# A change to a kernel

A Trainium2 kernel in raw Bass. Each change is traced through the code before it is run; then its result is given, and at the end why.

## The inputs

The reference program's inputs, by name, type and shape:

~~~text
L0_attn_x: float32 [4, 512, 256]
L0_attn_w_qa: float32 [256, 192]
L0_attn_q_norm_w: float32 [192]
L0_attn_w_qb: float32 [192, 3072]
L0_attn_w_kva: float32 [256, 128]
L0_attn_kv_norm_w: float32 [64]
L0_attn_w_kvb: float32 [64, 4096]
L0_attn_w_o: float32 [2048, 256]
L0_ffn_gate_w: float32 [64, 256]
L0_ffn_experts_w1: float32 [64, 176, 256]
L0_ffn_experts_w2: float32 [64, 256, 176]
L0_ffn_shared_gate_up: float32 [704, 256]
L0_ffn_shared_down: float32 [256, 352]
L1_attn_in_proj_w: float32 [1160, 256]
L1_attn_conv_w: float32 [512, 1, 4]
L1_attn_conv_b: float32 [512]
L1_attn_out_proj_w: float32 [256, 512]
L1_attn_A_log: float32 [8]
L1_attn_D_skip: float32 [512]
L1_attn_dt_bias: float32 [8]
L1_ffn_gate_w: float32 [704, 256]
L1_ffn_up_w: float32 [704, 256]
L1_ffn_down_w: float32 [256, 704]
L1_ffn_gate_s: float32 [704]
L1_ffn_up_s: float32 [704]
L1_ffn_down_s: float32 [256]
~~~

## The kernel

This version passes the check below. Parts that the changes do not touch are left out, as marked.

~~~python
import math
from contextlib import ExitStack
import numpy as np
import concourse.bass as bass
from concourse import mybir
F32 = mybir.dt.float32
BF16 = mybir.dt.bfloat16
ALU = mybir.AluOpType
ACT = mybir.ActivationFunctionType
AX = mybir.AxisListType
P = 128
BATCH, SEQ, DIM = 4, 512, 256
TOKENS = BATCH * SEQ
TILES = TOKENS // P
TB = SEQ // P
KC = DIM // P
HEADS, DN, DR, DV = 16, 128, 64, 128
QL, KVL = 192, 64
QL2 = QL - P
QE = KVL + DR
HG = 4
GROUPS = HEADS // HG
EXPERTS, EI, TOPK = 64, 176, 6
EA, EB = P, EI - P
ROWS = 2 * P
MAX_TILES = TOKENS * TOPK // ROWS + EXPERTS
LOOP_TILES = 8
# ... lines 28 to 30 left out
UPPER = EXPERTS * SPAN
# ... lines 32 to 44 left out
N_MARKS = TOKENS // ROWS + MAX_TILES // LOOP_TILES
def build(nc, a, out):
    ctx = ExitStack()
    with ctx:
        def sb(name, shape, dt=F32):
            return ctx.enter_context(nc.sbuf_tensor(name, shape, dt))
        def sem(name):
# ... lines 52 to 66 stand in the diff
        partition = tables[:, o:o + 1]
        full = tables[:, o + 1:o + TOKENS // ROWS]
# ... lines 69 to 74 stand in the diff
        mv = sb("mv", [P, TILES, 2])
        rstd = sb("rstd", [P, TILES])
        rvar = sb("rvar", [P, TILES])
        w_a = sb("w_a", [P, KC, 3 * P])
        qn1 = sb("qn1", [P, 1])
        qn2 = sb("qn2", [QL2, 1])
        kvn = sb("kvn", [KVL, 1])
# ... lines 82 to 96 left out
        r2 = sb("r2", [P, 14336])
# ... lines 98 to 101 left out
        zeros = gath1[:].rearrange("p k c -> p (k c)")[:, 0:4 * DIM]
# ... lines 103 to 109 left out
        def carve(arena, at, shape, parts=P):
            n = int(np.prod(shape))
            ap = arena[0:parts, at:at + n]
            if len(shape) == 2:
                ap = ap.rearrange("p (a b) -> p a b", a=shape[0])
            if len(shape) == 3:
                ap = ap.rearrange("p (a b c) -> p a b c", a=shape[0], b=shape[1])
            return ap, at + n
# ... lines 118 to 128 left out
        QT0, e = carve(r1, e, (HG, SEQ))
        QT1, e = carve(r1, e, (HG, SEQ))
        QT = (QT0, QT1)
# ... lines 132 to 134 left out
        wl1, e = carve(r2, 0, (HEADS, KVL))
        wl2, e = carve(r2, e, (GROUPS, P))
        wr1, e = carve(r2, e, (HEADS, DR))
        wr2, e = carve(r2, e, (HEADS, DR))
        cq1, e = carve(r2, e, (SEQ,))
        cq2, e = carve(r2, e, (SEQ,))
        KT, e = carve(r2, e, (SEQ,))
        V, e = carve(r2, e, (TB, KVL))
        prob, e = carve(r2, e, (4, SEQ))
        sq, e = carve(r2, e, (3, SEQ))
# ... lines 145 to 153 stand in the diff
        taken, _ = carve(scratch, 0, (TB, EXPERTS))
        taken_pad, e = carve(scratch, e, (TB, EXPERTS + 2))
        xn1_first, _ = carve(r2, 13312, (TB // 2, DIM))
# ... lines 157 to 161 left out
        before, e = carve(scratch, e, (TB + 1, EXPERTS))
# ... lines 163 to 216 left out
        bank = [ctx.enter_context(nc.psum_tensor(f"bank{i}", [P, 512], F32)) for i in range(8)]
        passed = dict.fromkeys(("act", "dve", "pe", "pool"), sem("passed"))
        loads = {k: sem(f"load_{k}") for k in ("first", "x", "tables", "prep", "w_o", "ffn0", "mamba", "ffn1", "out")}
        def hold(eng, who, s, value):
            eng.wait_ge(s, value).then_inc(passed[who], 1)
        block = ctx.enter_context(nc.Block())
        n_load = {}
        def load(eng, key, dst, src):
            eng.dma_start(dst, src).then_inc(loads[key], 16)
# ... lines 226 to 265 left out
        def loaded(eng, key):
            eng.wait_ge(loads[key], total_loads[key])
        total_loads = {"first": 96, "x": 16, "tables": 64, "prep": 32, "w_o": 16, "ffn0": 80, "mamba": 112, "ffn1": 112}
        class Norm:
            def __init__(self, name, at, banks, done=None):
                self.done = done or {k: sem(f"{name}_{k}") for k in ("stat", "root", "xn", "tr", "row")}
# ... lines 272 to 278 left out
        def norm_variance(dve, N, b):
# ... lines 280 to 284 left out
            nc.vector.tensor_scalar(N.var, N.mv[:, :, 1], LN_EPS, None, ALU.add).then_inc(N.done["stat"], 1)
            dve.wait_ge(N.done["stat"], done + TB + 1)
            nc.vector.reciprocal(N.var, N.var).then_inc(N.done["stat"], 1)
        def norm_root(act, N, b):
            act.wait_ge(N.done["stat"], NORM_STEPS * (b + 1))
            nc.scalar.activation(N.rstd, N.var, ACT.Sqrt).then_inc(N.done["root"], 1)
        def norm_apply(dve, N, b, to):
            dve.wait_ge(N.done["root"], b + 1)
# ... lines 293 to 295 left out
        def norm_tensor(pe, N, b, of, k, at=None):
# ... lines 297 to 301 left out
        def norm_evacuate(eng, copy, N, b, k, at=None, row="row"):
            at = N.banks[k] if at is None else at
            eng.wait_ge(N.done["tr"], KC * b + k + 1)
            copy(xnT[:, k, row_tokens(b)], bank[at][:]).then_inc(N.done[row], 1)
# ... lines 306 to 312 left out
        def norm_variance_half(dve, N, b, h):
# ... lines 314 to 319 left out
            nc.vector.tensor_scalar(N.var[:, t], N.mv[:, t, 1], LN_EPS, None, ALU.add).then_inc(N.done["stat"], 1)
            dve.wait_ge(N.done["stat"], done + TB // 2 + 1)
            nc.vector.reciprocal(N.var[:, t], N.var[:, t]).then_inc(N.done["stat"], 1)
        def norm_root_half(act, N, b, h):
            t = slice(HALVES[h][0], HALVES[h][-1] + 1)
            act.wait_ge(N.done["stat"], NORM_STEPS * b + (TB + 2) * (h + 1))
            nc.scalar.activation(N.rstd[:, t], N.var[:, t], ACT.Sqrt).then_inc(N.done["root"], 1)
        def norm_apply_half(dve, N, b, h, to):
            dve.wait_ge(N.done["root"], b + h + 1)
# ... lines 329 to 345 left out
        prep_w = sem("prep_w")
        consts = sem("consts")
        prep_out = sem("prep_out")
        def prep_queries(pe):
            loaded(pe, "prep")
# ... lines 351 to 360 stand in the diff
        VO_BANKS = (4, 5, 2, 3)
        def prep_values(pe):
            loaded(pe, "w_o")
            pe.wait_ge(A["kr"], 1)
            pe.wait_ge(A["v"], 1)
            for m, at in enumerate(VO_BANKS):
# ... lines 367 to 371 left out
                last.then_inc(prep_w, 1)
        def prep_queries_out(act):
            act.wait_ge(prep_w, 1)
            for m in range(2):
                nc.scalar.copy(wl1[:, 8 * m:8 * m + 8, :], bank[4 + m][:].rearrange("p (h c) -> p h c", h=8))\
                    .then_inc(prep_out, 1)
            nc.scalar.copy(wl2, bank[6][:].rearrange("p (g c) -> p g c", g=GROUPS)).then_inc(prep_out, 1)
        def prep_values_out(act):
            for m, at in enumerate(VO_BANKS):
                act.wait_ge(prep_w, m + 2)
# ... lines 382 to 389 stand in the diff
        NU = len(UNITS)
# ... lines 391 to 401 stand in the diff
        def values_at(g, at):
            if g % GROUPS == GROUPS - 1:
                return {6: 0, 10: 1, NU + LAG: 2}.get(at)
            return {8: 0, 10: 1, NU + 4: 2}.get(at)
        def unit(u):
            i, hs = UNITS[u]
            return i, hs, (i + 1) * P, slice(HG * i + hs[0], HG * i + hs[-1] + 1)
# ... lines 409 to 412 left out
            return bank[TRANS[(NU * g + u) % 2]]
        def need(eng, s, value):
            if value > 0:
# ... lines 416 to 426 stand in the diff
            return bank[(QUERY[m] if m < 2 else 2) if b else m]
        def output_bank(b, i):
            return bank[(QUERY[0], QUERY[1], QUERY[0], 5)[i] if b == BATCH - 1 else 4 + i % 2]
# ... lines 430 to 433 left out
        def att_tensor(pe):
            def project(b, m):
# ... lines 436 to 443 left out
                last.then_inc(A["proj"], 1)
            def mean_squares(b, n):
                to = square_bank(b)
                if n == 0:
                    pe.wait_ge(A["sq"], 3 * b + 2)
                    need(pe, A["exp"], NU * GROUPS * b)
                    nc.tensor.matmul(to[:], ones[:], sq[:, 0, :], start=True, stop=False)
                    nc.tensor.matmul(to[:], ones[0:QL2, :], sq[0:QL2, 1, :], start=False, stop=True)\
                        .then_inc(A["ms"], 1)
                else:
                    pe.wait_ge(A["sq"], 3 * b + 3)
                    pe.wait_ge(A["inv"], 4 * b + 1)
                    nc.tensor.matmul(to[:], ones[0:KVL, :], sq[0:KVL, 2, :], start=True, stop=True)\
                        .then_inc(A["ms"], 1)
            def row_values(b):
                pe.wait_ge(A["kv"], b + 1)
                for i in range(TB):
# ... lines 461 to 536 stand in the diff
                                            start=False, stop=(h == hs[-1]))
                last.then_inc(A["s"], 1)
            def transposes(g, u):
# ... lines 540 to 548 left out
            def values(g, n):
                tiles = VALUE_TILES[n]
                pe.wait_ge(A["pte"], NU * g + FIRST_UNIT[tiles[-1] + 1])
# ... lines 552 to 556 left out
                for i in tiles:
                    c = 2 * P * (i - tiles[0])
                    for j in range(i + 1):
                        for half in range(2):
                            p = prob_at(i) if i == 0 else prob_at(i)[:, j]
                            last = nc.tensor.matmul(
                                bank[VALUE][KVL * half:KVL * (half + 1), c:c + 2 * P], V[:, j, :],
# ... lines 564 to 566 left out
            def slot(g, at, with_next):
                first, final = g % GROUPS == 0, at >= NU
                if not final:
# ... lines 570 to 593 stand in the diff
                    transposes(g, u)
                elif u < 0 and not first:
                    transposes(g - 1, u + NU)
                if values_at(g, at) is not None:
                    values(g, values_at(g, at))
                elif not first and values_at(g - 1, at + NU) is not None:
# ... lines 600 to 616 left out
            def output(b, i):
                if b == BATCH - 1 and i < TB - 1:
                    pe.wait_ge(A["ote"], 3 * GROUPS * (b + 1) - (1 if i == TB - 2 else 2))
                    if i == TB - 2:
                        pe.wait_ge(A["res"], TB * b + 1)
                elif i == 0 or b == BATCH - 1:
                    pe.wait_ge(A["ote"], 3 * GROUPS * (b + 1))
                if b < BATCH - 1 and i >= 2:
                    pe.wait_ge(A["res"], TB * b + i - 1)
# ... lines 626 to 643 left out
            mean_squares(0, 1)
            prep_queries(pe)
            row_values(0)
            loaded(pe, "tables")
            pe.wait_ge(prep_out, 3)
# ... lines 649 to 656 stand in the diff
                more = b + 1 < BATCH
                for hg in range(GROUPS):
                    for at in range(NU):
                        slot(b * GROUPS + hg, at, hg + 1 < GROUPS)
# ... lines 661 to 665 left out
                if not more:
# ... lines 667 to 669 left out
                if not more:
                    route_logits(pe, b, 7, HALVES[0], b)
# ... lines 672 to 689 stand in the diff
                act.wait_ge(A["proj"], 3 * b + m + 1)
                nc.scalar.activation(sq[0:n, m, :], proj_bank(b, m)[0:n, :], ACT.Square,
                                     scale=1.0 / math.sqrt(width)).then_inc(A["sq"], 1)
            def root(b, n):
                act.wait_ge(A["inv"], 4 * b + 2 * n + 2)
                if n == 0:
                    nc.scalar.activation(rq, rq, ACT.Sqrt, scale=ATT_SCALE * ATT_SCALE).then_inc(A["root"], 1)
                else:
                    nc.scalar.activation(rk[0:KVL, :], rk[0:KVL, :], ACT.Sqrt).then_inc(A["root"], 1)
# ... lines 699 to 729 stand in the diff
                need(act, A["pt"], NU * g + u - 3)
                for m in range(len(hs)):
                    c, n = slice(m * w, (m + 1) * w), cols.start + m
# ... lines 733 to 735 left out
            def take_values(g, n):
# ... lines 737 to 740 left out
                hg = g % GROUPS
                for i in tiles:
                    c = 2 * P * (i - tiles[0])
                    last = nc.scalar.copy(OT[:, 2 * hg:2 * hg + 2, i * P:(i + 1) * P],
                                          bank[VALUE][:, c:c + 2 * P].rearrange("p (h l) -> p h l", h=2))
                last.then_inc(A["ote"], 1)
            def slot(g, at, with_next):
# ... lines 748 to 760 stand in the diff
                    take_values(g, values_at(g, at))
                elif g % GROUPS and values_at(g - 1, at + NU) is not None:
                    take_values(g - 1, values_at(g - 1, at + NU))
                if g >= GROUPS and g % GROUPS == 0:
                    if at == 3:
                        norm_evacuate(act, nc.scalar.copy, N1, g // GROUPS - 1, 0)
# ... lines 767 to 776 left out
            norm_evacuate(act, nc.scalar.copy, N0[1], 1, 0)
            norm_evacuate(act, nc.scalar.copy, N0[2], 2, 0)
            for k in range(KC):
                norm_evacuate(act, nc.scalar.copy, N0[3], 3, k)
            root(0, 0)
            root(0, 1)
# ... lines 783 to 791 stand in the diff
                    for at in range(NU):
                        slot(b * GROUPS + hg, at, hg + 1 < GROUPS)
                if more:
                    squares(b + 1, 2)
                else:
                    norm_root_half(act, N1, b, 0)
                    norm_evacuate_half(act, N1, b, 0, 7)
# ... lines 799 to 809 stand in the diff
                dve.wait_ge(A["proj"], 3 * b + 3)
                nc.vector.tensor_tensor(krope[KVL:QE, 0, :], proj_bank(b, 2)[KVL:QE, :], cosk[KVL:QE, :], ALU.mult)\
                    .then_inc(A["rope_a"], 1)
                nc.vector.tensor_tensor(krope[KVL:QE, 1, :], proj_bank(b, 1)[KVL:QE, :], sink[KVL:QE, :], ALU.mult)\
                    .then_inc(A["rope_a"], 1)
                dve.wait_ge(A["rope_a"], 2 * b + 2)
                nc.vector.tensor_tensor(KT[KVL:QE, :], krope[KVL:QE, 0, :], krope[KVL:QE, 1, :], ALU.add)\
                    .then_inc(A["kr"], 1)
            def inverse(b, n):
                r = rq if n == 0 else rk[0:KVL, :]
                dve.wait_ge(A["ms"], 2 * b + n + 1)
                nc.vector.tensor_scalar(r, square_bank(b)[:] if n == 0 else square_bank(b)[0:KVL, :], RMS_EPS, None, ALU.add)\
                    .then_inc(A["inv"], 1)
                dve.wait_ge(A["inv"], 4 * b + 2 * n + 1)
                nc.vector.reciprocal(r, r).then_inc(A["inv"], 1)
            def latents(b, n):
                dve.wait_ge(A["root"], 2 * b + n + 1)
                if n == 0:
                    nc.vector.scalar_tensor_tensor(out=cq1, in0=proj_bank(b, 0)[:], scalar=qn1[:], in1=rq,
                                                   op0=ALU.mult, op1=ALU.mult).then_inc(A["cq"], 1)
                    for r in (0, QL2):
                        nc.vector.scalar_tensor_tensor(out=cq2[r:r + QL2, :], in0=proj_bank(b, 1)[0:QL2, :], scalar=qn2[:],
                                                       in1=rq[0:QL2, :], op0=ALU.mult, op1=ALU.mult)\
                            .then_inc(A["cq"], 1)
                else:
                    nc.vector.scalar_tensor_tensor(out=KT[0:KVL, :], in0=proj_bank(b, 2)[0:KVL, :], scalar=kvn[:],
# ... lines 836 to 845 stand in the diff
                    .then_inc(A["res"], 1)
            def stats_of(b, i):
                dve.wait_ge(A["res"], TB * b + i + 1)
                norm_stats(dve, N1, b, i)
            def apply_norm(c):
                need(dve, M["sent"], 16 * TB * TOPK * c)
# ... lines 852 to 904 left out
            def evacuate(g, u):
# ... lines 906 to 910 left out
                if i == 0:
                    to = prob_at(0)
                    src = src.rearrange("p (h l) -> p h l", h=HG)
                elif len(hs) > 1:
                    to = prob_at(i)[:, :, hs[0]:hs[-1] + 1, :].rearrange("p j h l -> p j (h l)")
                    src = src.rearrange("p (j c) -> p j c", j=i + 1)
                else:
                    to = prob_at(i)[:, :, hs[0], :]
                    src = src.rearrange("p (j l) -> p j l", j=i + 1)
                nc.vector.tensor_copy(to, src).then_inc(A["pte"], 1)
# ... lines 921 to 977 left out
            for b in range(BATCH):
                more = b + 1 < BATCH
# ... lines 980 to 994 left out
                if more:
                    inverse(b + 1, 1)
                    latents(b + 1, 0)
                stats_of(b, 0)
                residual(b, 1)
# ... lines 1000 to 1048 stand in the diff
                    left = TB * TOPK - 7
                    for m in range(left):
                        send_behind(b, GROUPS - 1, m * NU // left, 7 + m)
        R = {k: sem(f"r_{k}") for k in
             ("lg", "lgs", "step", "sub", "exp", "mask", "count", "ranked", "slots", "ends", "row", "trips")}
        M = {k: sem(f"m_{k}") for k in
             ("sent", "tr", "trc", "up", "hid", "down", "ey", "back", "used",
              "sgate", "sup", "ssil", "shid", "sdown", "sacc")}
        ZERO_PARTS = 4
# ... lines 1058 to 1068 left out
        def route_logits(pe, c, at, tiles=range(TB), n=None):
# ... lines 1070 to 1081 left out
        def route_counts(pe, c, at, tiles=range(TB), n=None):
# ... lines 1083 to 1092 left out
        class Route:
# ... lines 1094 to 1096 left out
            def step(self, ins):
                self.steps += 1
                ins.then_inc(R["step"], 1)
                self.dve.wait_ge(R["step"], self.steps)
# ... lines 1101 to 1136 left out
            def ranks(self, c, at, tiles=range(TB), n=None):
                n, t = c if n is None else n, span_of(tiles)
                nc.vector.tensor_tensor(key[:, t, :], before[:, t, :], bank[at][:, columns_of(tiles)]
                                        .rearrange("p (t e) -> p t e", e=EXPERTS), ALU.add).then_inc(R["ranked"], 1)
# ... lines 1141 to 1158 left out
            def places(self, c, tiles=range(TB)):
                t = span_of(tiles)
                nc.vector.tensor_scalar(slots[:, TB * c + t.start:TB * c + t.stop, :], near8[:, t, 0:TOPK], -1.0,
                                        1.0 * FAR, ALU.mult, ALU.add).then_inc(R["slots"], 1)
# ... lines 1163 to 1209 left out
            def loop_counts(self):
                step, V_ = self.step, nc.vector
                marks = MAX_TILES // LOOP_TILES
# ... lines 1213 to 1232 left out
        def send(c, n):
            t, k = TB * c + n // TOPK, n % TOPK
            nc.gpsimd.indirect_dma_start(
                sent[:, :], bass.IndirectOffsetOnAxis(ap=slots[:, t, k:k + 1], axis=0),
                xn1_first[:, n // TOPK, :] if c == BATCH - 1 and n // TOPK in HALVES[0] else xn1[:, n // TOPK, :],
                None).then_inc(M["sent"], 16)
# ... lines 1239 to 1294 left out
        def experts_sp(sp):
            steps = steps_of(sp)
# ... lines 1297 to 1319 left out
        def experts_tensor(pe):
            last_it = last_step(pe)
            def turn(it, j):
                slot = j % ROW_SLOTS
                hold(pe, "pe", loaded_rows[slot], 16 * (LT8 // ROW_SLOTS) * it + 16 * (j // ROW_SLOTS) + 16)
                hold(pe, "pe", M["trc"], LT8 * it + j - 1 + START)
                for k in range(KC):
                    for half in range(2):
                        c = (2 * k + half) * P
                        last = nc.tensor.transpose(bank[j % 2][:, c:c + P],
                                                   eraw[:, slot, half * DIM + k * P:half * DIM + (k + 1) * P], ident)
                last.then_inc(M["tr"], 1)
# ... lines 1332 to 1352 left out
            def down_wide(it, q):
                pe.wait_ge(M["hid"], LT8 * it + 2 * q + 1 + START)
                pe.wait_ge(M["ey"], LT8 * it + 2 * q - 2 + START)
                to = bank[4 + 2 * (q % 2)], bank[5 + 2 * (q % 2)]
# ... lines 1357 to 1361 left out
            def down_rest(it, q):
                to = bank[4 + 2 * (q % 2)], bank[5 + 2 * (q % 2)]
# ... lines 1364 to 1392 left out
        def experts_scalar(act):
            steps = steps_of(act)
# ... lines 1395 to 1420 left out
        def experts_vector(dve):
            last_it = last_step(dve)
            def turned(it, j):
                q, t = j // 2, j % 2
                dve.wait_ge(M["tr"], LT8 * it + j + 1 + START)
                hold(dve, "dve", M["up"], LT8 * it + 2 * q - 2 + START)
                nc.vector.tensor_copy(eT[:, q % 2, t * KC * ROWS:(t + 1) * KC * ROWS], bank[t][:])\
                    .then_inc(M["trc"], 1)
# ... lines 1429 to 1502 left out
        S = {k: sem(f"s_{k}") for k in
             ("aneg", "pad", "br", "brc", "tap", "conv", "act", "z", "zs", "bcd", "bcde", "dt", "dexp", "dln", "adt",
              "xt", "bct", "bcte", "cum", "es", "au", "seg", "lt", "g", "gm", "mt", "xd1", "xd", "skip",
              "st0", "decay", "st", "yo", "yb", "y1", "ysum", "y4", "out", "res")}
# ... lines 1507 to 1604 left out
            nc.vector.tensor_tensor(xt, bank[at][:, 0:DIM], xt, ALU.add).then_inc(F["res"], 1)
        def ssm_tensor(pe):
# ... lines 1607 to 1617 left out
            def steps(b):
# ... lines 1619 to 1776 left out
        def ssm_scalar(act):
# ... lines 1778 to 1822 left out
            for b in range(BATCH):
                f, n, more = b - 1, TB * b, b + 1 < BATCH
# ... lines 1825 to 1858 left out
        def ssm_vector(dve):
# ... lines 1860 to 1974 left out
            for b in range(BATCH):
                f, n, more = b - 1, TB * b, b + 1 < BATCH
# ... lines 1977 to 2056 left out
        def _(sp):
            issue_loads(sp)
            sp.wait_ge(consts, 1)
            part = UPPER * DIM // P // ZERO_PARTS
# ... lines 2061 to 2074 left out
            for g in range(BATCH):
                sp.wait_ge(F["res"], TB * (g + 1))
# ... lines 2077 to 2080 left out
        def _(pool):
# ... lines 2082 to 2085 left out
            nc.gpsimd.memset(zeros, 0.0).then_inc(consts, 1)
            nc.gpsimd.memset(ones[:], 1.0).then_inc(consts, 1)
            loaded(pool, "first")
            nc.gpsimd.tensor_copy(identb[:], ident).then_inc(consts, 1)
            nc.gpsimd.tensor_copy(futureb[:], future).then_inc(consts, 1)
# ... lines 2091 to 2093 left out
            pool.wait_ge(M["sent"], 16 * TB * TOPK * (BATCH - 1))
# ... lines 2095 to 2128 left out
        def _(dve):
# ... lines 2130 to 2170 left out
            for i in range(TB):
                return_late_add(dve, i)
                dve.wait_ge(M["used"], FIRM * TB + (TOPK - FIRM) * (i + 1))
# ... lines 2174 to 2188 left out
        def _(pe):
# ... lines 2190 to 2199 left out
            nc.tensor.transpose(bank[7][0:8, 2 * P:3 * P], least[:], ident).then_inc(R["row"], 1)
# ... lines 2201 to 2216 left out
def shape_tables():
    r = np.arange(P)
    ident = np.eye(P, dtype=np.float32)
    future = np.where(r[None, :] > r[:, None], -1e30, 0.0)
    le = (r[:, None] <= r[None, :]).astype(np.float32)
    gt = (r[:, None] > r[None, :]).astype(np.float32)
    f = np.float32
    pos2 = np.arange(0, DR, 2, dtype=f)
    inv = f(1.0) / np.power(f(10000.0), pos2 / f(DR)).astype(f)
    wavelen = f(2.0 * np.pi) / inv
    ramp = np.clip((f(1024) / wavelen - f(1.0)) / f(3.0), f(0), f(1)).astype(f)
    inv = (inv * (f(1.0) - ramp) + inv / f(16.0) * ramp).astype(f)
    freqs = np.outer(np.arange(SEQ, dtype=f), inv).astype(f)
    emb = np.concatenate([freqs, freqs], axis=-1)
# ... lines 2231 to 2242 stand in the diff
    w_kvb = i["L0_attn_w_kvb"].reshape(KVL, HEADS, 2, DN)
    w_qa, w_kva = i["L0_attn_w_qa"], i["L0_attn_w_kva"]
    kr = w_kva[:, KVL:]
    w_a = np.concatenate([w_qa, kr[:, DR // 2:], kr[:, :DR // 2], w_kva], axis=1)
    w1, w2 = (i[f"L0_ffn_experts_w{n}"].transpose(0, 2, 1) for n in (1, 2))
    columns = lambda v: c(np.pad(v, (0, P * len(FF_CHUNKS) - INTER)).reshape(len(FF_CHUNKS), P).T)
# ... lines 2249 to 2288 left out
~~~

## The check

Each version is built for the chip and then run in the instruction-level simulator with its race detector on. The run must end, and the outputs must be finite and agree with the reference within bounds. A version can fail by a data race, a semaphore race, a deadlock, NaN or inf, wrong values, a read of memory that it has not written, or a refusal by the build. The simulator fills memory that was never written with NaN and refuses most reads of bytes that still belong to an earlier tile.

## Change 1, to the kernel above

~~~diff
--- before.py
+++ after.py
@@ -52,15 +52,12 @@
             return ctx.enter_context(nc.semaphore(name))
         x = sb("x", [P, TILES, DIM])
         xnT = sb("xnT", [P, KC, TOKENS])
-        tables = sb("tables", [P, 4 * P + TB * DR * 2 + 2 * SEQ + N_MARKS + EXPERTS])
+        tables = sb("tables", [P, 4 * P + 2 * SEQ + N_MARKS + EXPERTS])
         ident = tables[:, 0:P]
         future = tables[:, P:2 * P]
         le = tables[:, 2 * P:3 * P]
         gt = tables[:, 3 * P:4 * P]
         o = 4 * P
-        cosq = tables[:, o:o + TB * DR].rearrange("p (i d) -> p i d", i=TB)
-        sinq = tables[:, o + TB * DR:o + 2 * TB * DR].rearrange("p (i d) -> p i d", i=TB)
-        o += 2 * TB * DR
         cosk = tables[:, o:o + SEQ]
         sink = tables[:, o + SEQ:o + 2 * SEQ]
         o += 2 * SEQ
@@ -69,6 +66,7 @@
         loop_marks = tables[:, o + TOKENS // ROWS:o + N_MARKS]
         above = tables[:, o + N_MARKS:o + N_MARKS + EXPERTS]
         ones = sb("ones", [P, P])
+        KT_even = sb("KT_even", [P, SEQ])
         identb = sb("identb", [P, P], BF16)
         futureb = sb("futureb", [P, P], BF16)
         stats = sb("stats", [P, TILES, 6])
@@ -145,9 +143,9 @@
         rq, e = carve(r2, e, (SEQ,))
         rk, e = carve(r2, e, (SEQ,))
         krope, e = carve(r2, e, (2, SEQ))
-        qs, e = carve(r2, e, (TB, HG * DR))
-        qtmp, e = carve(r2, e, (2, HG * DR))
-        qtmp_v = krope.rearrange("p a b -> p (a b)")[:, 0:2 * HG * DR].rearrange("p (a b) -> p a b", a=2)
+        q, e = carve(r2, e, (2, SEQ))
+        qh, e = carve(r2, e, (2, SEQ))
+        assert e <= 13312
         xn1, e = carve(r1, HEADS // 2 * SEQ + 2 * HG * SEQ, (TB, DIM))
         key, e = carve(r1, e, (TB, EXPERTS))
         lgs, e = carve(scratch, 0, (TB, EXPERTS + 2))
@@ -351,10 +349,10 @@
             pe.wait_ge(N0[0].done["row"], BATCH + 1)
             pe.wait_ge(N0[0].done["row_v"], BATCH - 1)
             for h in range(HEADS):
-                c = (h % 8) * KVL
+                c = ((h ^ 1) % 8) * KVL
                 nc.tensor.matmul(bank[4 + h // 8][:, c:c + KVL], wqbT[:, h, 0:P], wkvT[:, 0, h, :],
                                  start=True, stop=True)
-                r, c = QL2 * (h // 2 % 2), h // HG * P + h % 2 * KVL
+                r, c = QL2 * (h // 2 % 2), h // HG * P + (1 - h % 2) * KVL
                 last = nc.tensor.matmul(bank[6][r:r + QL2, c:c + KVL], wqbT[:, h, P:QL], wkvT[:, 0, h, :],
                                         start=True, stop=True)
             last.then_inc(prep_w, 1)
@@ -382,8 +380,8 @@
                 nc.scalar.copy(wvo[:, 2 * m:2 * m + 2, :], bank[at][:].rearrange("p (h c) -> p h c", h=2))\
                     .then_inc(prep_out, 1)
         A = {k: sem(f"a_{k}") for k in
-             ("proj", "sq", "ms", "root", "inv", "cq", "kr", "rope_a", "kv", "vt", "v",
-              "q", "qs", "rope_p", "rope_pa", "rope_v", "rope_va", "qt", "qte",
+             ("proj", "sq", "ms", "root", "inv", "cq", "kr", "rope_a", "kv", "ke", "vt", "v",
+              "q", "qs", "rope_p", "rope_pa", "rope_v", "rope_va",
               "s", "max", "exp", "rr", "norm", "pt", "pte", "pv", "ote", "y", "res")}
         UNITS = [(0, range(HG)), (1, range(0, 2)), (1, range(2, HG))]
         UNITS += [(i, range(h, h + 1)) for i in range(2, TB) for h in range(HG)]
@@ -391,11 +389,13 @@
         FIRST_UNIT = [min(u for u in range(NU) if UNITS[u][0] == i) for i in range(TB)] + [NU]
         LAG = 3
         SCORE, TRANS, VALUE, QUERY = (0, 1, 2), (4, 5), 6, (3, 7)
-        QSTEPS = TB + 2
-        ROPES_AT = {1: 0, 3: 1}
-        LATENTS_AT = {5: 0, 6: 1}
-        LATENTS_OUT = {7: 0, 8: 1}
-        TURN_AT = {9: 0, 10: 1}
+        QSTEPS = 4
+        ROPES_AT = {0: 0, 1: 1}
+        ROPES_OUT = {2: (0, range(0, 3)), 3: (0, range(3, 5)), 4: (1, range(0, 3)), 5: (1, range(3, 5))}
+        LATENTS_AT = {6: 0, 7: 1}
+        LATENTS_OUT = {8: 0, 9: 1}
+        TURN_ROWS = DR // 2
+        FIRST_LATENTS = ((0, 1), (1, 3))
         PROJECT_AT = {3: 0, 6: 1}
         OUTPUT_AT = {8: 0, 9: 1}
         VALUE_TILES = ((0, 1), (2,), (3,))
@@ -416,11 +416,9 @@
                 eng.wait_ge(s, value)
         def row_tokens(b):
             return slice(b * SEQ, (b + 1) * SEQ) if isinstance(b, int) else bass.ds(b * SEQ, SEQ)
-        def first_turns(b):
-            return 2 * b + 4 * (GROUPS - 1) * b
-        def turns_before(g, i):
+        def ropes_before(g):
             b, hg = g // GROUPS, g % GROUPS
-            return first_turns(b) + 2 + TB * (hg - 1) + i
+            return (1 + 2 * (GROUPS - 1)) * b + (2 * hg - 1 if hg else 0)
         def score_bank(g, u):
             return bank[SCORE[(NU * g + u) % len(SCORE)]]
         def proj_bank(b, m):
@@ -461,76 +459,51 @@
                     last = nc.tensor.transpose(square_bank(b)[:, i * KVL:(i + 1) * KVL],
                                                KT[0:KVL, i * P:(i + 1) * P], ident[0:KVL, 0:KVL])
                 last.then_inc(A["vt"], 1)
-            def rope_product(g, half, at):
-                heads_ = slice(g % GROUPS * HG, (g % GROUPS + 1) * HG)
-                for t in range(2):
-                    i = 2 * half + t
-                    nc.tensor.matmul(bank[at[t]][:, 0:HG * DR], cq1[:, i * P:(i + 1) * P],
-                                     wr1[:, heads_, :].rearrange("p h c -> p (h c)"), start=True, stop=False)
-                for t in range(2):
-                    i, r = 2 * half + t, slice(QL2 * t, QL2 * (t + 1))
-                    nc.tensor.matmul(bank[at[t]][:, 0:HG * DR], cq2[r, i * P:(i + 1) * P],
-                                     wr2[r, heads_, :].rearrange("p h c -> p (h c)"), start=False, stop=True)\
-                        .then_inc(A["q"], 1)
-            def latent_product(g, at, part):
-                hg, c = g % GROUPS, slice(part * 2 * P, (part + 1) * 2 * P)
+            def query_product(at, wide, rest, part):
+                c = slice(part * 2 * P, (part + 1) * 2 * P)
                 for p in range(2):
-                    h = hg * HG + 2 * p
-                    nc.tensor.matmul(bank[at[p]][:, c], wl1[:, h:h + 2, :].rearrange("p h c -> p (h c)"), cq1[:, c],
-                                     start=True, stop=False)
+                    nc.tensor.matmul(bank[at[p]][:, c], wide[p], cq1[:, c], start=True, stop=False)
                 for p in range(2):
-                    r = slice(QL2 * p, QL2 * (p + 1))
-                    last = nc.tensor.matmul(bank[at[p]][:, c], wl2[r, hg, :], cq2[r, c], start=False, stop=True)
+                    last = nc.tensor.matmul(bank[at[p]][:, c], rest[p], cq2[QL2 * p:QL2 * (p + 1), c],
+                                            start=False, stop=True)
                 if part:
                     last.then_inc(A["q"], 1)
-            def rope_transposes(half, at):
-                for p in range(2):
-                    for t in range(2):
-                        last = nc.tensor.transpose(bank[at][:, (2 * p + t) * P:(2 * p + t + 1) * P],
-                                                   qs[:, 2 * half + t, p * P:(p + 1) * P], ident)
-                last.then_inc(A["qt"], 1)
-            def turned(g, i):
-                b = g // GROUPS
-                if g % GROUPS:
-                    pe.wait_ge(A["rope_p"], turns_before(g, i) + 1)
-                elif i % 2:
-                    pe.wait_ge(A["rope_v"], 2 * b + i // 2 + 1)
-                else:
-                    pe.wait_ge(A["rope_p"], first_turns(b) + i // 2 + 1)
+            def rope_product(g, at, part):
+                h = g % GROUPS * HG
+                wide = [wr1[:, h + 2 * p:h + 2 * p + 2, :].rearrange("p h c -> p (h c)") for p in range(2)]
+                rest = [wr2[QL2 * p:QL2 * (p + 1), h + 2 * p:h + 2 * p + 2, :].rearrange("p h c -> p (h c)")
+                        for p in range(2)]
+                query_product(at, wide, rest, part)
+            def latent_product(g, at, part):
+                hg = g % GROUPS
+                h = hg * HG
+                wide = [wl1[:, h + 2 * p:h + 2 * p + 2, :].rearrange("p h c -> p (h c)") for p in range(2)]
+                rest = [wl2[QL2 * p:QL2 * (p + 1), hg, :] for p in range(2)]
+                query_product(at, wide, rest, part)
             def first_ropes(b):
-                g = GROUPS * b
                 pe.wait_ge(A["cq"], 3 * b + 3)
-                rope_product(g, 0, (6, 7))
-                rope_product(g, 1, (1, 3) if b else (0, 1))
+                for part in range(2):
+                    rope_product(GROUPS * b, (6, 7), part)
             def first_latents(b):
-                g = GROUPS * b
-                pe.wait_ge(A["qs"], QSTEPS * g + 2)
                 for part in range(2):
-                    latent_product(g, (6, 7), part)
-            def first_turned(b, half):
-                g = GROUPS * b
-                if half == 0 and b:
-                    pe.wait_ge(A["res"], TB * b - 1)
-                if half == 0 and b == 0:
-                    pe.wait_ge(prep_out, 3 + len(VO_BANKS))
-                if half == 1:
-                    pe.wait_ge(A["qs"], QSTEPS * g + TB)
-                    pe.wait_ge(A["v"], b + 1)
-                turned(g, 2 * half)
-                turned(g, 2 * half + 1)
-                rope_transposes(half, (4, 3)[half])
+                    latent_product(GROUPS * b, FIRST_LATENTS[b > 0], part)
             def scores(g, u):
                 i, hs, w, _ = unit(u)
                 need(pe, A["exp"], NU * g + u - len(SCORE) + 1)
                 if u == 0:
                     pe.wait_ge(A["qs"], QSTEPS * (g + 1))
-                if u in (FIRST_UNIT[0], FIRST_UNIT[2]):
-                    pe.wait_ge(A["qte"], 2 * g + i // 2 + 1)
+                    pe.wait_ge(A["rope_p"], ropes_before(g) + (2 if g % GROUPS else 1))
                 if u == 0 and g % GROUPS == 0:
+                    pe.wait_ge(A["rope_v"], g // GROUPS + 1)
                     pe.wait_ge(A["kr"], g // GROUPS + 1)
+                    pe.wait_ge(A["ke"], 2 * (g // GROUPS + 1))
+                    pe.wait_ge(A["v"], g // GROUPS + 1)
+                if u == 0 and g == 0:
+                    pe.wait_ge(prep_out, 3 + len(VO_BANKS))
                 at = score_bank(g, u)
                 for m, h in enumerate(hs):
-                    nc.tensor.matmul(at[:, m * w:(m + 1) * w], QT[g % 2][:, h, i * P:(i + 1) * P], KT[:, 0:w],
+                    nc.tensor.matmul(at[:, m * w:(m + 1) * w], QT[g % 2][:, h, i * P:(i + 1) * P],
+                                     (KT_even, KT)[h % 2][:, 0:w],
                                      start=(m == 0), stop=False)
                 for m, h in enumerate(hs):
                     last = nc.tensor.matmul(at[:, m * w + i * P:(m + 1) * w], identb[:], futureb[:],
@@ -570,24 +543,13 @@
                     scores(g, at)
                 if not final and with_next:
                     if at in ROPES_AT:
-                        half = ROPES_AT[at]
-                        if half == 0:
-                            pe.wait_ge(A["qte"], 2 * (g + 1))
-                        else:
-                            pe.wait_ge(A["qs"], QSTEPS * (g + 1) + 2)
-                        rope_product(g + 1, half, QUERY)
+                        rope_product(g + 1, QUERY, ROPES_AT[at])
                     if at in LATENTS_AT:
-                        pe.wait_ge(A["qs"], QSTEPS * (g + 1) + TB)
+                        pe.wait_ge(A["qs"], QSTEPS * (g + 1) + 2)
                         latent_product(g + 1, QUERY, LATENTS_AT[at])
-                    if at in TURN_AT:
-                        half = TURN_AT[at]
-                        pe.wait_ge(A["qs"], QSTEPS * (g + 1) + TB + half + 1)
-                        turned(g + 1, 2 * half + 1)
-                        rope_transposes(half, QUERY[half])
                 if not final and g % GROUPS == GROUPS - 1 and g + 1 < BATCH * GROUPS and at in PROJECT_AT:
                     project((g + 1) // GROUPS, PROJECT_AT[at])
                 if first and at == LAG:
-                    pe.wait_ge(A["qte"], 2 * (g + 1))
                     need(pe, A["res"], TB * (g // GROUPS))
                 u = at - LAG
                 if 0 <= u < NU:
@@ -649,8 +611,6 @@
             first_ropes(0)
             prep_values(pe)
             first_latents(0)
-            first_turned(0, 0)
-            first_turned(0, 1)
             pe.wait_ge(consts, 4)
             loaded(pe, "ffn0")
             for b in range(BATCH):
@@ -672,18 +632,13 @@
                     output(b, 3)
                     break
                 output(b, 0)
-                if more:
-                    mean_squares(b + 1, 1)
+                mean_squares(b + 1, 1)
                 output(b, 1)
+                first_ropes(b + 1)
+                row_values(b + 1)
+                first_latents(b + 1)
                 output(b, 2)
-                if more:
-                    row_values(b + 1)
-                    first_ropes(b + 1)
-                    first_latents(b + 1)
-                    first_turned(b + 1, 0)
                 output(b, 3)
-                if more:
-                    first_turned(b + 1, 1)
         def att_scalar(act):
             def squares(b, m):
                 n, width = ((P, QL), (QL2, QL), (KVL, KVL))[m]
@@ -699,31 +654,33 @@
             def row_values(b):
                 act.wait_ge(A["vt"], b + 1)
                 nc.scalar.copy(V.rearrange("p i c -> p (i c)"), square_bank(b)[:, 0:TB * KVL]).then_inc(A["v"], 1)
-            def q_copy(g, i, at):
-                act.wait_ge(A["q"], (TB + 1) * g + i + 1)
-                nc.scalar.copy(qs[:, i, :], bank[at][:, 0:HG * DR]).then_inc(A["qs"], 1)
-            def pairs(t):
-                return t.rearrange("p (a m) l -> p a m l", a=2)
+            def q_copy(g, p, at, steps):
+                act.wait_ge(A["q"], 2 * g + 1)
+                for n in steps:
+                    if n == 0:
+                        last = nc.scalar.copy(q[:, p, :], bank[at][:])
+                    else:
+                        m = n - 1
+                        last = nc.scalar.copy(qh[TURN_ROWS * m:TURN_ROWS * (m + 1), p, :],
+                                              bank[at][TURN_ROWS * (m ^ 1):TURN_ROWS * ((m ^ 1) + 1), :])
+                if steps[-1] == 4:
+                    last.then_inc(A["qs"], 1 if g % GROUPS else 2)
             def ql_copy(g, p, at):
-                act.wait_ge(A["q"], (TB + 1) * (g + 1))
-                for m in range(2):
-                    last = nc.scalar.copy(QT[g % 2][0:KVL, 2 * p + m, :], bank[at][KVL * m:KVL * (m + 1), :])
-                last.then_inc(A["qs"], 1)
-            def qt_copy(g, half, at):
-                act.wait_ge(A["qt"], 2 * g + half + 1)
-                for m in range(2):
-                    last = nc.scalar.copy(pairs(QT[g % 2])[KVL:QE, :, m, half * 2 * P:(half + 1) * 2 * P],
-                                          bank[at][DR * m:DR * (m + 1), :].rearrange("p (a l) -> p a l", a=2))
-                last.then_inc(A["qte"], 1)
+                act.wait_ge(A["q"], 2 * (g + 1))
+                nc.scalar.copy(QT[g % 2][0:KVL, 2 * p + 1, :], bank[at][0:KVL, :])
+                nc.scalar.copy(QT[g % 2][KVL:QE, 2 * p, :], bank[at][KVL:QE, :]).then_inc(A["qs"], 1)
+            def even_keys(b, n):
+                if n == 0:
+                    act.wait_ge(A["kr"], b + 1)
+                    nc.scalar.copy(KT_even[0:DR, :], KT[KVL:QE, :]).then_inc(A["ke"], 1)
+                else:
+                    act.wait_ge(A["kv"], b + 1)
+                    nc.scalar.copy(KT_even[DR:QE, :], KT[0:KVL, :]).then_inc(A["ke"], 1)
             def first_ropes(b):
-                for i, at in enumerate((6, 7, 1, 3) if b else (6, 7, 0, 1)):
-                    q_copy(GROUPS * b, i, at)
+                q_copy(GROUPS * b, 0, 6, range(5))
             def first_latents(b):
-                for p, at in enumerate((6, 7)):
+                for p, at in enumerate(FIRST_LATENTS[b > 0]):
                     ql_copy(GROUPS * b, p, at)
-            def first_turned(b):
-                for half, at in enumerate((4, 3)):
-                    qt_copy(GROUPS * b, half, at)
             def exps(g, u):
                 i, hs, w, cols = unit(u)
                 act.wait_ge(A["max"], NU * g + u + 1)
@@ -748,13 +705,11 @@
                 if at < NU:
                     exps(g, at)
                 if at < NU and with_next:
-                    if at in ROPES_AT:
-                        for t in range(2):
-                            q_copy(g + 1, 2 * ROPES_AT[at] + t, QUERY[t])
+                    if at in ROPES_OUT:
+                        p, steps = ROPES_OUT[at]
+                        q_copy(g + 1, p, QUERY[p], steps)
                     if at in LATENTS_OUT:
                         ql_copy(g + 1, LATENTS_OUT[at], QUERY[LATENTS_OUT[at]])
-                    if at in TURN_AT:
-                        qt_copy(g + 1, TURN_AT[at], QUERY[TURN_AT[at]])
                 if at < NU and g % GROUPS == GROUPS - 1 and g + 1 < BATCH * GROUPS and at - 1 in PROJECT_AT:
                     squares((g + 1) // GROUPS, PROJECT_AT[at - 1])
                 if values_at(g, at) is not None:
@@ -783,9 +738,10 @@
             prep_queries_out(act)
             row_values(0)
             first_ropes(0)
+            even_keys(0, 0)
+            even_keys(0, 1)
             prep_values_out(act)
             first_latents(0)
-            first_turned(0)
             for b in range(BATCH):
                 more = b + 1 < BATCH
                 for hg in range(GROUPS):
@@ -799,11 +755,12 @@
                 slot(b * GROUPS + GROUPS - 1, NU + LAG, False)
                 if more:
                     root(b + 1, 0)
+                    even_keys(b + 1, 0)
                     root(b + 1, 1)
+                    first_ropes(b + 1)
                     row_values(b + 1)
-                    first_ropes(b + 1)
+                    even_keys(b + 1, 1)
                     first_latents(b + 1)
-                    first_turned(b + 1)
                     norm_root(act, N1, b)
         def att_vector(dve, route):
             def rope_keys(b):
@@ -836,10 +793,18 @@
                                                    in1=rk[0:KVL, :], op0=ALU.mult, op1=ALU.mult)\
                         .then_inc(A["kv"], 1)
             def first_ropes(b):
-                for n, i in enumerate((1, 3)):
-                    dve.wait_ge(A["qs"], QSTEPS * GROUPS * b + i + 1)
-                    rope(nc.vector, dve, i, A["rope_va"], 6 * b + 3 * n + 3, A["rope_v"], qtmp_v)
-                    dve.wait_ge(A["rope_v"], 2 * b + n + 1)
+                dve.wait_ge(A["q"], 2 * GROUPS * b + 1)
+                nc.vector.tensor_tensor(q[:, 1, :], bank[7][:], cosk, ALU.mult).then_inc(A["rope_va"], 1)
+                for m in range(4):
+                    to, of = (slice(TURN_ROWS * k, TURN_ROWS * (k + 1)) for k in (m, m ^ 1))
+                    nc.vector.scalar_tensor_tensor(out=qh[to, 1, :], in0=bank[7][of, :], scalar=-1.0, in1=sink[of, :],
+                                                   op0=ALU.mult, op1=ALU.mult).then_inc(A["rope_va"], 1)
+                dve.wait_ge(A["rope_va"], 5 * (b + 1))
+                if b == 0:
+                    dve.wait_ge(prep_w, 1 + len(VO_BANKS))
+                nc.vector.tensor_tensor(QT0[0:DR, 2, :], q[0:DR, 1, :], qh[0:DR, 1, :], ALU.add)
+                nc.vector.tensor_tensor(QT0[DR:QE, 3, :], q[DR:QE, 1, :], qh[DR:QE, 1, :], ALU.add)\
+                    .then_inc(A["rope_v"], 1)
             def residual(b, i):
                 dve.wait_ge(A["y"], TB * b + i + 1)
                 nc.vector.tensor_tensor(x[:, b * TB + i, :], output_bank(b, i)[:, 0:DIM], x[:, b * TB + i, :], ALU.add)\
@@ -1000,49 +965,42 @@
                 if more:
                     latents(b + 1, 1)
                 stats_of(b, 1)
+                if more:
+                    first_ropes(b + 1)
                 residual(b, 2)
                 stats_of(b, 2)
-                if more:
-                    first_ropes(b + 1)
                 residual(b, 3)
                 stats_of(b, 3)
                 norm_variance(dve, N1, b)
-        def rope(api, eng, i, parts_done, n_parts, done, tmp):
-            q = qs[:, i, :].rearrange("p (h c) -> p h c", h=HG)
-            ta = tmp[:, 0, :].rearrange("p (h c) -> p h c", h=HG)
-            tb = tmp[:, 1, :].rearrange("p (h c) -> p h c", h=HG)
-            half = DR // 2
-            c = cosq[:, i, :].unsqueeze(1).to_broadcast([P, HG, DR])
-            s1 = sinq[:, i, 0:half].unsqueeze(1).to_broadcast([P, HG, half])
-            s2 = sinq[:, i, half:DR].unsqueeze(1).to_broadcast([P, HG, half])
-            api.tensor_tensor(ta, q, c, ALU.mult).then_inc(parts_done, 1)
-            api.tensor_tensor(tb[:, :, 0:half], q[:, :, half:DR], s1, ALU.mult).then_inc(parts_done, 1)
-            api.tensor_tensor(tb[:, :, half:DR], q[:, :, 0:half], s2, ALU.mult).then_inc(parts_done, 1)
-            eng.wait_ge(parts_done, n_parts)
-            api.tensor_tensor(q, ta, tb, ALU.add).then_inc(done, 1)
         def att_pool(pool):
             n = 0
-            def turn(g, i):
+            def turn(g, p):
                 nonlocal n
-                pool.wait_ge(A["qs"], QSTEPS * g + i + 1)
+                pool.wait_ge(A["qs"], QSTEPS * g + p + 1)
                 need(pool, A["rope_p"], n)
-                rope(nc.gpsimd, pool, i, A["rope_pa"], 3 * n + 3, A["rope_p"], qtmp)
+                nc.gpsimd.tensor_tensor(q[:, p, :], q[:, p, :], cosk, ALU.mult).then_inc(A["rope_pa"], 1)
+                nc.gpsimd.tensor_tensor(qh[:, p, :], qh[:, p, :], sink, ALU.mult).then_inc(A["rope_pa"], 1)
                 n += 1
+                pool.wait_ge(A["rope_pa"], 2 * n)
+                if g == 0:
+                    pool.wait_ge(prep_w, 1 + len(VO_BANKS))
+                nc.gpsimd.tensor_tensor(QT[g % 2][0:DR, 2 * p, :], q[0:DR, p, :], qh[0:DR, p, :], ALU.add)
+                nc.gpsimd.tensor_tensor(QT[g % 2][DR:QE, 2 * p + 1, :], q[DR:QE, p, :], qh[DR:QE, p, :], ALU.add)\
+                    .then_inc(A["rope_p"], 1)
             def send_behind(b, hg, u, m):
                 pool.wait_ge(A["exp"], NU * (GROUPS * b + hg) + u + 1)
                 send(b - 1, m)
             for b in range(BATCH):
-                for i in (0, 2):
-                    turn(GROUPS * b, i)
+                turn(GROUPS * b, 0)
                 for hg in range(1, GROUPS):
                     if b and hg == GROUPS - 1:
                         send_ready(pool, b - 1)
                         send_behind(b, hg - 1, 0, 0)
                         send_behind(b, hg - 1, 1, 1)
-                    for i in range(TB):
-                        turn(GROUPS * b + hg, i)
-                        if b and hg == GROUPS - 1 and i < 2:
-                            send(b - 1, 2 + i)
+                    for p in range(2):
+                        turn(GROUPS * b + hg, p)
+                        if b and hg == GROUPS - 1:
+                            send(b - 1, 2 + p)
                 if b:
                     for m, u in enumerate((8, 9, 10)):
                         send_behind(b, GROUPS - 2, u, 4 + m)
@@ -2231,12 +2189,11 @@
     factor = f(0.1 * math.log(16.0) + 1.0)
     cos, sin = np.cos(emb) * factor, np.sin(emb) * factor
     sin[:, :DR // 2] *= -1
-    tok = [t.reshape(TB, P, DR).transpose(1, 0, 2).reshape(P, TB * DR) for t in (cos, sin)]
-    feat = [np.concatenate([np.zeros((KVL, SEQ)), t.T], axis=0) for t in (cos, sin)]
+    feat = [np.concatenate([t.T, t.T], axis=0) for t in (cos, sin)]
     marks = [r[:, None]] + [np.tile(ROWS * np.arange(1, TOKENS // ROWS), (P, 1)),
                             np.tile(LOOP_TILES * np.arange(MAX_TILES // LOOP_TILES), (P, 1)),
                             np.tile(FAR + 1 - SPAN * np.arange(EXPERTS), (P, 1))]
-    return np.concatenate([ident, future, le, gt, *tok, *feat, *marks], axis=1).astype(f)
+    return np.concatenate([ident, future, le, gt, *feat, *marks], axis=1).astype(f)
 def lay_out(i):
     c = np.ascontiguousarray
     w_qb = i["L0_attn_w_qb"].reshape(QL, HEADS, DN + DR)
~~~

### Trace

1. Hunks in order.
   - Tables lose `cosq`/`sinq` (512 columns), and `KT_even` [P, SEQ] is added.
   - r2 carves `q`, `qh` (each 2 x 512) in place of `qs`, `qtmp`.
   - The prep columns are swapped by head parity.
   - Semaphores `ke` in; `qt`, `qte` out. `QSTEPS` is 4, with new slot maps.
   - `turns_before` becomes `ropes_before`.
   - PE: feature-major `rope_product`, the latent product, new waits in `scores`, transposes removed, batch boundary reordered.
   - ACT: `q_copy`, `ql_copy`, `even_keys`.
   - DVE: `first_ropes` from bank 7. Pool: `turn` per head pair. Host: `feat` doubled.

2. Space. `KT_even` adds 2048 bytes per partition and tables lose 2048, so the net is 0. r2: wl1 1024, wl2 1536, wr1 2560, wr2 3584, cq1 4096, cq2 4608, KT 5120, V 5376, prob 7424, sq 8960, rq 9472, rk 9984, krope 11008, q 12032, qh 13056. This is below 13312, where `xn1_first` starts. Hidden aliases of 12544..13056 cannot be read.

3. Does the layout agree? Head 2p's rope product is in rows 0:64 and head 2p+1's in rows 64:128. Latents use swapped columns `((h ^ 1) % 8) * KVL` and `(1 - h % 2) * KVL`, so the odd head lands in rows 0:64. `ql_copy` puts rows 0:64 into head 2p+1 and rows 64:128 into head 2p. The even query is therefore rope|latent, and `KT_even` holds KT[KVL:QE] in 0:64 and KT[0:KVL] in 64:128. The odd query is latent|rope, like KT. `(KT_even, KT)[h % 2]` matches.

4. Are the signs right? ACT writes qh block m from block m^1 (32 rows), and Pool multiplies by `sink`, whose first half of each 64 is negated. DVE multiplies source block `of` by -1 and `sink[of]`. Both halves of emb are equal and those of `sink` are opposite in sign, so -sink[of] = sink[to]. `rope_keys` reads cosk and sink at 64:128, still the same t.T. Values hold.

5. Operand rules. The `scalar_tensor_tensor` has in0 in PSUM and in1 in SBUF; only one tensor is PSUM. Starts are 0, 32, 64, 96 with 32 rows. The DVE and Pool adds take both SBUF inputs at the same start partition, so the quadrant hazard does not arise. Pool touches no PSUM, and all PSUM writes come from PE.

6. Counts. `q`: rope part 1 +1, latents part 1 +1, so 2 per group; waits are 2g+1 and 2g+2. `qs`: g=0 gives +2, then 1+1 = 4; g=1 gives 1+1+1+1, total 8. Pool turn(0,0) waits 1, turn(1,1) waits 6, turn(15,1) waits 62. `rope_p`: 7 per batch. g=1 waits 1+2=3 (one turn, then two); g=4 waits 7+1=8; g=15 waits 21+5+2=28, the final total. `rope_va` is 5 per batch, `rope_pa` 2 per turn, `ke` 2 per batch. All agree.

7. Two PSUM column parts share a bank. Part 1's `start=True` clears the bits of the whole bank, but part 0's sum is already complete and its data stays. Each part's `rest` follows its `wide` before the next start. The row tiles at 0 and 64 go to different banks.

8. Banks at b=0. Ropes go to 6 and 7 after cq>=3 and prep_out>=3, as before. Latents go to 0 and 1: their last readers are the cq and rope_keys instructions, covered by cq>=3 and by `pe.wait_ge(A["kr"], 1)` in `prep_values`. scores(0,0) waits qs>=4 (banks 0, 1, 6), rope_v>=1 (bank 7) and prep_out>=7 (2 to 5). rope_product(1) into 3 and 7 comes after that.

9. Banks at b>0. Latents at 1 and 3: bank 1 is covered by `need(pe, A["exp"], NU * GROUPS * b)` in `mean_squares`, bank 3 by cq. Bank 6 is covered by output(b,0)'s `ote` wait. Does moving ropes ahead of `row_values` hit `square_bank`? Its body is hidden. The old code wrote 6, 7, 1 and 3 after those transposes with no wait on `v`, so a square bank among them would already have raced. The new `v` wait guards reuse by scores.

10. The removed `qte` waits protected banks 3, 4 and 7 and QT. Nothing now transposes queries into bank 4; output's bank-4/5 reads keep `need(pe, A["res"], TB * (g // GROUPS))`. QT readiness is carried by `qs`, `rope_p` and `rope_v`.

11. Steady slots. PE writes the rope product at slots 0 and 1; ACT reads bank 3 at 2, 3 and bank 7 at 4, 5. PE slot 6 waits qs 4(g+1)+2, met by ACT slot 5, whose exps need scores and transposes already issued. Latents are copied out at 8 and 9. No cycle there. The next group's slot 0 has waited for all four `qs` steps.

12. Is q/qh overwritten while Pool reads? q_copy(g+1) needs PE's rope product(g+1), issued after scores(g,0), which waited for both turns of g. For a first group, `rope_v` covers DVE's half. QT[g%2] is written for g+1 only after PE has passed all scores of g-1, through q and qs. The slot closes in order.

13. In `turn` and DVE `first_ropes` only the second add increments. DVE's queue is strict FIFO. The Trainium skill's GPSIMD page says consecutive Pool instructions are no barrier between cores, but also that an instruction completes only when all eight cores are done, idle ones sending a dummy. Each core takes its instructions in order, so the second add's completion implies the first. The multiplies before the adds are waited with `rope_pa`.

14. KT_even rewrite for b+1: `even_keys(b+1, 0)` waits kr, which waits proj 3(b+1)+3, after all scores of b. DVE's later write to KT waits on `root`, which ACT issues after its KT reads.

15. Deadlock at the boundary. PE: output 1, ropes (cq), row_values (kv), latents, output 2 (res). DVE: latents 0, residual 1, latents 1, stats, first_ropes (q), residual 2. ACT: root 0, ke, root 1, ropes, V, ke, latents. No cycle. At b=0 DVE's first_ropes waits prep_w>=5, and PE's `prep_values` waits kr; so rope_keys(0) must come first on DVE. That prologue is left out. ACT's even_keys(0,0) needs the same kr.

16. Initial bytes. Pool and DVE writes into QT0 wait for `prep_w` 5; ACT's come after `prep_values_out`. cosk for Pool is ordered through PE's `loaded(pe, "tables")`, then q, then qs. How `tables` is sliced by its loads is left out.

17. Weighing. No printed line gives a fault. The riskiest new access is Pool's write into QT with the later read by scores, closed by `pe.wait_ge(A["rope_p"], ropes_before(g) + (2 if g % GROUPS else 1))`. What remains is in the hidden DVE prologue and hidden aliases. The forecast is that the version passes.

Verdict before the run: it passes the check (chance of passing: 82 in 100).

### Result

The version failed with a data race.

~~~text
RaceCondition: Serialization hazard (Pool instruction with Q7 core 4 reading SBUF partitions 64-79 then Pool instruction with Q7 core 0 reading SBUF partitions 64-79): the earlier instruction completes at semaphore $175 >= 32 and engine Pool has only waited for $175 >= 0 when the current instruction issues; two Q7 cores both reading, or both writing, the same 16 SBUF partitions at the same time can corrupt data and hang the Pool engine (seen on trn2 hardware). Make the Pool engine wait for the earlier instruction's completion before it issues the current one.
Earlier instruction:
I-618 :  PL DMACopy out=[dt.float32@sent_set:[[256, 133120], [1, 256]]] in=[dt.float32@r1_set+8192:[[9472, 128], [1, 256]], dt.uint32@slots_set+1:[[96, 128], [1, 1]], R[Pool_last_index_616]] queue=qPoolDynamic mode=Copy oob_is_err=True cce_op=AluOpType.bypass single_packet=False ant_dge_precooked=False  update:S[m_sent]+=16
Current instruction:
I-625 :  PL TensorTensor out=[dt.float32@r1_set+612864:[[9472, 64], [1, 512]]] in=[dt.float32@r2_set+928512:[[14336, 64], [1, 512]], dt.float32@r2_set+929536:[[14336, 64], [1, 512]]] op=AluOpType.add  update:S[a_rope_p]++1
~~~

## Trying a fix

The message names the second `send` (slots column 1, completing at `m_sent` 32) and the upper add of `turn(7, 0)`: r2 offset 928512 is 64 * 14336 + 11008, which is `q` at row 64. Pool counts cores from the operand's start, so `DR:QE` puts core 0 on partitions 64-79, where the 128-partition send uses core 4. The change's upper add set this off; step 13 considers only the two adds. `rope_pa` orders the multiplies, not the send. A repair must wait for every issued send before that add: 24 per earlier chunk, plus 2 + p in the last group. The mirror slip follows: `send(b - 1, 2 + p)` starts with the add unfinished. Waiting for `rope_p` at the end of `turn` closes that for every successor, replacing the wait at its head.

~~~diff
--- before.py
+++ after.py
@@ -978,5 +978,4 @@
                 nonlocal n
                 pool.wait_ge(A["qs"], QSTEPS * g + p + 1)
-                need(pool, A["rope_p"], n)
                 nc.gpsimd.tensor_tensor(q[:, p, :], q[:, p, :], cosk, ALU.mult).then_inc(A["rope_pa"], 1)
                 nc.gpsimd.tensor_tensor(qh[:, p, :], qh[:, p, :], sink, ALU.mult).then_inc(A["rope_pa"], 1)
@@ -986,6 +985,9 @@
                     pool.wait_ge(prep_w, 1 + len(VO_BANKS))
                 nc.gpsimd.tensor_tensor(QT[g % 2][0:DR, 2 * p, :], q[0:DR, p, :], qh[0:DR, p, :], ALU.add)
+                b, hg = g // GROUPS, g % GROUPS
+                need(pool, M["sent"], 16 * (TB * TOPK * (b - 1) + (2 + p) * (hg == GROUPS - 1)))
                 nc.gpsimd.tensor_tensor(QT[g % 2][DR:QE, 2 * p + 1, :], q[DR:QE, p, :], qh[DR:QE, p, :], ALU.add)\
                     .then_inc(A["rope_p"], 1)
+                pool.wait_ge(A["rope_p"], n)
             def send_behind(b, hg, u, m):
                 pool.wait_ge(A["exp"], NU * (GROUPS * b + hg) + u + 1)
~~~

Batch 1 waits for 32 and 48 in its last group; batch 2 waits for 384, then 416 and 432; batch 3 starts at 768. Each equals the sends already issued, so the waits end, and later sends are ordered after them. Batch 0 gives a negative count, which `need` skips. `rope_p` reaches n by the add just issued. No space changes. What remains is a second fault that this stop hid, or a Pool instruction in left-out lines. Chance of passing: 83 in 100.

The patched version passed the check.

The run confirms that the version passes with both orders added; no run tested either order alone, and the patched version was not run on a chip. The patch cures the fault and gives up overlap of Pool's upper add with sends in flight. "A repair must wait for every issued send" is too strong: adds whose operands start at partition 0 would also remove the clash. "Step 13 considers only the two adds" is too narrow: that step also weighs the multiplies before them.

## Why change 1 failed

Two Q7 cores must not both read, or both write, the same 16 partitions at once; the message states this rule, and the hazard is real on trn2. In a Pool compute instruction, cores count from the operand's start partition. Before the change, Pool's `rope` worked on whole-partition operands such as `qs[:, i, :]`, so core k stayed on partitions 16k to 16k+15, as in a send, and needed no wait for one.

The trace in hindsight. Step 13 went wrong by omission. It weighed "the second add" only against the instructions inside `turn`. The `send_behind(b, hg - 1, 1, 1)` just before it, on the same engine, was not set beside it. Step 5 checked start partitions, those of Pool's adds included, for the operand rules and the Vector quadrant hazard, but not for how Pool assigns its cores.

The printed code shows the pair, so step 17's "No printed line gives a fault" is false. The wait `need(pool, A["rope_p"], n)`, which the change left as it was, orders one turn's shifted add before the next turn's full-width multiplies, but it does not cover a send.

The reverse order was missed too: in the last group of each batch after the first, the shifted add is followed at once by `send(b - 1, 2 + p)`, with no printed wait for `rope_p` between them. The message does not name that pair; the patched version orders it by the wait at the end of `turn`.

Step 17 named Pool's write into QT as the riskiest access, but closed it only toward PE. Step 12 names the wrong buffer: group g+1 writes `QT[(g + 1) % 2]`, which the scores of g-1 read, and the order it gives for that buffer holds. The layout, signs and counts in steps 2, 3, 4 and 6 recount correctly.

To carry over. When a change gives a Pool compute instruction an operand that starts above partition 0, map its Q7 cores from that start. Then look for every other Pool instruction or Pool-issued DMA, before or after it, that could be in flight at the same time and in which a different core reads 16 partitions that this one reads, or writes 16 partitions that this one writes. For each such pair, check that the earlier one is known to be complete before Pool issues the later one.
